# A change to a kernel

A Trainium2 kernel in raw Bass. Each change is traced through the code before it is run; then its result is given, and at the end why.

## The inputs

From the reference program:

~~~python
kernel_name = 'mk_decoder_preln_d1_seqx_r8_5bf762'
~~~

The reference program's inputs, by name, type and shape:

~~~text
x: float32 [32, 128, 128]
ctx_1024: float32 [32, 128, 128]
fside_Bx16xSxS2_0: float32 [32, 16, 128, 128]
fside_SxS2_0: float32 [128, 128]
mask_BxS2_bf0: bool [32, 128]
L0_attn_Wq: float32 [128, 128]
L0_attn_Wk: float32 [128, 128]
L0_attn_Wv: float32 [128, 128]
L0_attn_Wf: float32 [128, 256]
L0_attn_g_norm_w: float32 [32]
L0_attn_Wo: float32 [128, 128]
L0_xattn_Wq: float32 [128, 128]
L0_xattn_bq: float32 [128]
L0_xattn_Wk: float32 [128, 128]
L0_xattn_bk: float32 [128]
L0_xattn_Wv: float32 [128, 128]
L0_xattn_bv: float32 [128]
L0_xattn_Wo: float32 [128, 128]
L0_xattn_bo: float32 [128]
L0_ffn_wi: float32 [512, 128]
L0_ffn_bi: float32 [512]
L0_ffn_wo: float32 [128, 512]
L0_ffn_bo: float32 [128]
L0_ffn_lora_A: float32 [8, 16, 128]
L0_ffn_lora_B: float32 [8, 512, 16]
L0_ffn_gate_w: float32 [8, 128]
L0_ffn_gate_b: float32 [8]
~~~

## The kernel

This version passes the check below. Parts that the changes do not touch are left out, as marked.

~~~python
import concourse.bass as bass
from concourse import mybir
from contextlib import ExitStack
B, T, D = 32, 128, 128
GH, GK, GM = 4, 32, 64
XH, XD = 16, 8
XG = 4
NI = XH // XG
F, E, R = 512, 8, 16
FC = F // 128
PAIRS = B // 2
GROUP = 4
# ... lines 13 to 15 left out
GATE_DIV = 8.0
def need(engine, semaphore, count):
    if isinstance(count, int) and count <= 0:
        return
    engine.wait_ge(semaphore, count)
# ... lines 21 to 27 left out
def decoder(nc, x, ctx_in, fside, amask, kmask, g_wq, g_wk, g_wv, g_wf, g_norm, g_wo,
# ... lines 29 to 31 left out
    ALU, ACT, AX = mybir.AluOpType, mybir.ActivationFunctionType, mybir.AxisListType
    stack = ExitStack()
    with stack:
        def sb(name, shape, dt=fp32):
            return stack.enter_context(nc.sbuf_tensor(name, shape, dt))
        def sem(name):
            return stack.enter_context(nc.semaphore(name))
        X = sb("X", [128, B, D])
        ident = sb("ident", [128, 128])
        ones = sb("ones", [128, 128])
        minus_half = sb("minus_half", [128, 16])
# ... lines 43 to 51 left out
        g_norm_col = sb("g_norm_col", [128, 1])
        mask_a = sb("mask_a", [128, 128])
# ... lines 54 to 63 stand in the diff
        bk_col = sb("bk_col", [128, 1])
        bv_col = sb("bv_col", [128, 1])
# ... lines 66 to 84 left out
        before = sb("before", [128, E, E])
# ... lines 86 to 109 left out
        banks = stack.enter_context(nc.psum_tensor("banks", [128, 8, 512], fp32))
# ... lines 111 to 117 left out
        s_km = sem("key_mask_loaded")
# ... lines 119 to 129 left out
        def bank(i):
            return banks[:, i, :]
# ... lines 132 to 170 left out
        def fill(pool, *tiles):
            for tile, value in tiles:
                pool_step(pool, nc.gpsimd.memset(tile[:], value))
        def keep(pool, m, op, base, pattern, per_partition, other=0.0):
            pool_step(pool, nc.gpsimd.affine_select(out=m[:], in_=m[:], compare_op=op, fill=other, base=base,
                                                    pattern=pattern, channel_multiplier=per_partition))
        def in_block(pool, m, heads, width):
            keep(pool, m, ALU.is_ge, 0, [[-width, heads]], 1)
            keep(pool, m, ALU.is_ge, width - 1, [[width, heads]], -1)
        def setup_identity(pool):
            fill(pool, (minus_half, -0.5), (minus_one, -1.0), (slot_eps, GK * EPS), (eps_tile, EPS), (ident, 0.0))
# ... lines 182 to 192 stand in the diff
                keep(pool, rows, ALU.is_ge, GK - 1, [[GK, 2]], -1)
            pool.sem_inc(s_masks, 1)
# ... lines 195 to 244 left out
        def setup_vector_1(dve):
# ... lines 246 to 256 left out
            nc.vector.tensor_scalar(g_wo_sb[:], g_wo_raw[:], g_norm_col[:], float(GK) ** 0.5, ALU.mult,
                                    ALU.mult).then_inc(s_dconst, 1)
# ... lines 259 to 266 left out
        Ep = carve([128, 2, 2, 256])
        sp_ = carve([128, 2, 2, 256])
        spT = carve([128, 2, 2, 2, 128])
        vS = carve([128, 2, 2, 128])
# ... lines 271 to 287 stand in the diff
        LS = carve([128, 2, 512])
        sg = carve([128, 512])
        dec = carve([128, 2, 256])
# ... lines 291 to 307 stand in the diff
            def queries_keys_gates():
                need(pe, G["xT"], t + 1)
                need(pe, G["silu"], t)
                both = xT[:, par, :, :].rearrange("p b t -> p (b t)")
# ... lines 312 to 317 left out
            def decay_sums():
# ... lines 319 to 322 left out
                nc.tensor.matmul(bank(3), tri_centred[:], LS[:, 1, :], start=True, stop=True).then_inc(G["csum"], 1)
            def values():
                p, q = t - 1, 1 - par
                need(pe, G["s"], p + 1)
                for b in range(2):
                    last = nc.tensor.matmul(bank(3)[:, 128 * b:128 * b + 128], xT[:, q, b, :], g_wv_sb[:], start=True, stop=True)
                last.then_inc(G["vp"], 1)
            def s_turned():
# ... lines 331 to 337 stand in the diff
                        last = nc.tensor.transpose(bank(2)[:, 128 * i:128 * i + 128], sp_[:, q, b, 128 * c:128 * c + 128], ident[:])
                last.then_inc(G["sTp"], 1)
            def attention():
                p, q = t - 2, par
                need(pe, G["qbd"], p + 1)
                need(pe, G["shift"], p)
                for b in range(2):
                    for g in range(2):
                        rows = slice(64 * g, 64 * g + 64)
# ... lines 347 to 349 left out
            def slot_logits():
                p, q = t - 2, par
                need(pe, G["am"], p + 1)
                for b in range(2):
                    for h in range(GH):
                        last = nc.tensor.matmul(bank(4)[:, 256 * b + GM * h:256 * b + GM * h + GM], Am[:, 4 * (h // 2) + 2 * b + h % 2, :],
# ... lines 356 to 362 stand in the diff
                    for c in range(2):
                        i = 2 * b + c
                        last = nc.tensor.transpose(bank(7)[:, 128 * i:128 * i + 128], pp[:, b, 128 * c:128 * c + 128], ident[:])
                last.then_inc(G["ppTp"], 1)
            def slot_mix():
# ... lines 368 to 371 left out
                for b in range(2):
                    for c in range(2):
                        for half in range(2):
                            rows, i = slice(64 * half, 64 * half + 64), 2 * b + c
# ... lines 376 to 378 left out
            def outputs():
                p, q = t - 3, 1 - par
                need(pe, G["bm"], p + 1)
# ... lines 382 to 397 stand in the diff
                for b in range(2):
                    last = nc.tensor.matmul(bank(3)[:, 128 * b:128 * b + 128], onT[:, b, :], g_wo_sb[:], start=True, stop=True)
                last.then_inc(G["y"], 1)
# ... lines 401 to 411 stand in the diff
                slot_logits()
            if gate:
                queries_keys_gates()
            if mix:
                outputs()
# ... lines 417 to 424 stand in the diff
            need(act, G["neg"], p + 1)
            need(act, G["xTp"], p)
            for b in range(2):
                last = nc.scalar.activation(xn[:, b, :], X[:, 2 * p + b, :] if isinstance(p, int) else
# ... lines 429 to 435 stand in the diff
                nc.scalar.copy(xT[:, par, :, :], bank(2)[:, 0:256].rearrange("p (b t) -> p b t", b=2)).then_inc(G["xT"], 1)
# ... lines 437 to 440 left out
            def exps():
                need(act, G["abs"], t + 1)
                nc.scalar.activation(wk[:], wk[:], ACT.Exp, scale=-1.0).then_inc(G["exp1"], 1)
            def logs():
                need(act, G["exp1"], t + 1)
                nc.scalar.activation(wk[:], wk[:], ACT.Ln, bias=1.0).then_inc(G["ln"], 1)
            def sigmoids():
# ... lines 448 to 450 left out
                nc.scalar.activation(sg[:], LS[:, 0, :], ACT.Exp).then_inc(G["sig"], 1)
            def decays():
# ... lines 453 to 455 left out
                nc.scalar.activation(dec[:].rearrange("p b m -> p (b m)"), LS[:, 1, :], ACT.Exp, scale=1.0 / GATE_DIV).then_inc(G["dec"], 1)
            def decay_exps():
                p, q = t - 1, 1 - par
                need(act, G["csum"], p + 1)
                need(act, G["s"], p)
                need(act, G["pp"], p - 1)
# ... lines 462 to 472 stand in the diff
                need(act, G["b"], p - 1)
                nc.scalar.copy(spT[:, q, :, :, :].rearrange("p b c t -> p (b c t)"), bank(2)).then_inc(G["sT"], 1)
            def slot_exps():
# ... lines 476 to 507 stand in the diff
            if gate:
                exps()
            if mix:
# ... lines 511 to 523 stand in the diff
                nc.vector.bn_stats(stats[:, b, :], X[:, 2 * p + b, :]).then_inc(G["stats"], 1)
            need(dve, G["neg"], p)
# ... lines 526 to 532 stand in the diff
                need(dve, G["csum"], p)
# ... lines 534 to 537 left out
            def silu():
# ... lines 539 to 541 left out
                nc.vector.tensor_tensor(qkT[:, q, :, :, :].rearrange("p w b t -> p (w b t)"), bank(0), sg[:],
                                        ALU.mult).then_inc(G["silu"], 1)
            def slots():
# ... lines 545 to 548 left out
                nc.vector.scalar_tensor_tensor(sp_[:, q, :, :].rearrange("p b m -> p (b m)"),
                                               dec[:].rearrange("p b m -> p (b m)"), 1.0, bank(3),
                                               ALU.subtract, ALU.mult).then_inc(G["s"], 1)
            def causal_attention():
# ... lines 553 to 555 left out
                nc.vector.tensor_tensor(Am[:], banks[:, 4:6, :].rearrange("p a (h t) -> p (a h) t", t=128),
                                        bc(mask_a[:], 2 * GH), ALU.mult).then_inc(G["am"], 1)
            def slot_logits():
# ... lines 559 to 561 left out
                nc.vector.tensor_tensor(lgp, lgp, Ep[:, q, :, :].rearrange("p b (h m) -> p (b h) m", m=GM), ALU.mult).then_inc(G["lgts"], 1)
            def slot_maxima():
                p = t - 2
                lgp = bank(4).rearrange("p (h m) -> p h m", m=GM)
                need(dve, G["lgts"], p + 1)
                nc.vector.tensor_reduce(mx[:], lgp, AX.X, ALU.max).then_inc(G["mx"], 1)
                need(dve, G["mx"], p + 1)
# ... lines 569 to 588 stand in the diff
                x1 = X[:, bass.ds(2 * p, 2), :]
                nc.vector.tensor_tensor(x1, bank(3)[:, 0:256].rearrange("p (b d) -> p b d", b=2), x1, ALU.add).then_inc(G["x1"], 1)
# ... lines 591 to 598 left out
            if ahead:
                statistics()
            if intra:
                slot_logits()
# ... lines 603 to 612 stand in the diff
                log_sigmoid()
        def gsa_rstd(pool, p):
# ... lines 615 to 617 left out
            nc.gpsimd.tensor_tensor(lower[:, 0:2], meanvar[:, 0:2, 0], minus_one[:, 0:2], ALU.mult).then_inc(G["lower"], 1)
            nc.gpsimd.tensor_tensor(vareps[:, 0:2], meanvar[:, 0:2, 1], eps_tile[:, 0:2], ALU.add).then_inc(G["vareps"], 1)
            need(pool, G["lower"], p + 1)
            need(pool, G["vareps"], p + 1)
            need(pool, G["xn"], p)
# ... lines 623 to 629 stand in the diff
                need(pool, G["a"], p - 1)
                queries = qkT[:, q, 0, :, :][:, :, None, :].broadcast_to([128, 2, 2, 128])
                heads = head_mask[:, None, :, None].broadcast_to([128, 2, 2, 128])
                nc.gpsimd.tensor_tensor(qbd[:, q, :, :, :], queries, heads, ALU.mult).then_inc(G["qbd"], 1)
            def squares():
                p, q = t - 3, 1 - par
# ... lines 636 to 683 stand in the diff
            with engine.Fori(6, PAIRS - 2, 2) as t:
# ... lines 685 to 692 left out
        qx = sb("c_q", [128, 2, 128])
        kx = sb("c_k", [128, 128])
        VPAD = XG * (32 + XD)
        vp = sb("c_vpad", [128, 2, NI * VPAD])
# ... lines 697 to 699 left out
        kbd = carve([128, 2, XG, 128])
# ... lines 701 to 704 left out
        C = {n: sem("c_" + n) for n in (
            "stats", "aggr", "vareps", "rstd", "xn", "xbias", "Tp", "T", "qkp", "q", "k", "kbd", "cm", "fm",
            "sc", "tt", "ex", "pt", "ptD", "ptA", "vp", "v", "pv", "ln", "rc", "oT", "yp", "x2")}
# ... lines 708 to 712 left out
        def first_batches(n):
            return isinstance(n, int) and n < 2
        def score_bank(n, i):
            return bank((FIRST_BANKS if first_batches(n) else SCORE_BANKS)[i])
        def x_masks(dve, k, q):
            need(dve, C["fm"], 2 * k - 2)
            km = kmask_sb[:, bass.ds(k * T, T)]
            nc.vector.scalar_tensor_tensor(cm[:, q, :], km, -3.0e38, half_mask[:], ALU.mult, ALU.add).then_inc(C["cm"], 1)
        def x_biases(pool, k, m, q, half):
            heads = slice(HALF * half, HALF * half + HALF)
            need(pool, C["cm"], k + 1)
            need(pool, s_fs[q][half], 16 * (m + 1))
            need(pool, C["tt"], 4 * k - 6 + 2 * half)
            nc.gpsimd.tensor_tensor(fm[:, q, heads, :], fs[:, q, heads, :], bc(cm[:, q, :], HALF), ALU.add).then_inc(C["fm"], 1)
# ... lines 727 to 763 stand in the diff
            def weights_turned(i):
                need(pe, C["ex"], 4 * n + i + 1)
                if i == 1:
                    need(pe, C["ptA"], n)
# ... lines 768 to 772 left out
            def mix_values():
# ... lines 774 to 784 left out
            def project_out():
                need(pe, C["oT"], n)
# ... lines 787 to 816 stand in the diff
            def exps(batch, par, i):
                need(act, C["tt"], 4 * batch + i + 1)
                for h in range(XG * i, XG * i + XG):
                    last = nc.scalar.activation(P[:, par, h, :], P[:, par, h, :], ACT.Exp, bias=mn[:, par, h:h + 1], scale=-1.0)
                last.then_inc(C["ex"], 1)
            def inputs_turned():
                need(act, C["Tp"], n + 3)
                need(act, C["vp"], n + 1)
                nc.scalar.copy(xcT[:, q, :, :].rearrange("p w t -> p (w t)"), bank(0)[:, 0:256]).then_inc(C["T"], 1)
            def keys():
                need(act, C["qkp"], n + 3)
                need(act, C["kbd"], n + 2)
                nc.scalar.activation(kx[:], bank(0)[:, 128:256], ACT.Identity, bias=bk_col[:]).then_inc(C["k"], 1)
            def queries():
                need(act, C["qkp"], n + 3)
                need(act, C["sc"], 4 * n + 4)
                nc.scalar.activation(qx[:, q, :], bank(0)[:, 0:128], ACT.Identity, bias=bq_col[:],
                                     scale=0.5 * float(XD) ** -0.5).then_inc(C["q"], 1)
            def values():
                need(act, C["vp"], n + 2)
                need(act, C["pv"], n)
                dst = vp[:, o, :].rearrange("p (i j w) -> p i j w", i=NI, j=XG)[:, :, :, 0:XD]
                nc.scalar.copy(dst, bank(0)[:, 128:256].rearrange("p (i j d) -> p i j d", i=NI, j=XG)).then_inc(C["v"], 1)
            def denominator_logs():
                need(act, C["pv"], n)
                need(act, C["rc"], n - 1)
                nc.scalar.activation(log_den[:], bank(7)[:, 128:256], ACT.Ln).then_inc(C["ln"], 1)
            def denominators_inverted():
                need(act, C["ln"], n)
                need(act, C["oT"], n - 1)
                nc.scalar.activation(inv_den[:], log_den[:], ACT.Exp, scale=-1.0).then_inc(C["rc"], 1)
            def weights_turned():
# ... lines 849 to 873 stand in the diff
            n = 2 * m + q + k
            return X[:, n, :] if isinstance(n, int) else X[:, bass.ds(n, 1), :].rearrange("p a d -> p (a d)")
        def x_vector(dve, m, q, norm, project, scores, attend, finish):
            n = 2 * m + q
            o = 1 - q
            def score(i):
# ... lines 880 to 887 left out
                last.then_inc(C["tt"], 1)
# ... lines 889 to 896 left out
            def normalise():
                need(dve, C["rstd"], n + 4)
                need(dve, C["Tp"], n + 3)
                nc.vector.tensor_scalar(xn2[:], x_row(m, q, 3), meanvar[:, 0, 0:1], rstd[:, 0:1],
                                        ALU.subtract, ALU.mult).then_inc(C["xn"], 1)
            def weights_turned(i):
                need(dve, C["pt"], 4 * n + i + 1)
                need(dve, C["pv"], n - 1)
                nc.vector.tensor_copy(PTs[:, q, i, :], bank(2 + i % 2)).then_inc(C["ptD"], 1)
            def outputs():
                need(dve, C["rc"], n)
                need(dve, C["yp"], n - 1)
                nc.vector.tensor_tensor(oTs[:], bank(7)[:, 0:128], inv_den[:], ALU.mult).then_inc(C["oT"], 1)
            def add_to_stream():
# ... lines 911 to 941 stand in the diff
            def output_bias():
                need(pool, C["xn"], n + 3)
                nc.gpsimd.tensor_tensor(x_row(m, q, 2), x_row(m, q, 2), x_bias[:], ALU.add).then_inc(C["xbias"], 1)
            def roots():
                need(pool, C["aggr"], n + 4)
                need(pool, C["rstd"], n + 3)
                nc.gpsimd.tensor_tensor(vareps[:, 0:1], meanvar[:, 0, 1:2], eps_tile[:, 0:1], ALU.add).then_inc(C["vareps"], 1)
                need(pool, C["vareps"], n + 4)
                need(pool, C["xn"], n + 3)
                nc.gpsimd.tensor_tensor(rstd[:, 0:1], vareps[:, 0:1], minus_half[:, 0:1], ALU.pow).then_inc(C["rstd"], 1)
            def keys_apart():
                need(pool, C["k"], n + 3)
                need(pool, C["sc"], 4 * n + 4)
                nc.gpsimd.tensor_tensor(kbd[:, q, :, :], bc(kx[:], XG), inner(k_mask[:], 128), ALU.mult).then_inc(C["kbd"], 1)
            if isinstance(n, int) and n < 0:
                if norm:
                    roots()
                if project:
                    keys_apart()
                    output_bias()
                return
# ... lines 963 to 973 stand in the diff
        def x_loop(engine, step):
# ... lines 975 to 977 left out
        def x_loads(sp):
            def load(m, q):
# ... lines 980 to 982 left out
                bias = fside[bass.ds(n, 1)].rearrange("o h t s -> (o t) h s")
                for half in range(2):
                    heads = slice(HALF * half, HALF * half + HALF)
                    need(sp, C["fm"], 2 * n - 3 + half)
                    sp.dma_start(fs[:, q, heads, :], bias[:, heads, :]).then_inc(s_fs[q][half], 16)
# ... lines 988 to 1020 left out
        def f_tensor(pe, m, q, norm, route, expert):
            t = 2 * m + q
            def x_turned():
                need(pe, M["xn"], t + 1)
                need(pe, M["uT"], t)
                for b in range(GROUP):
                    last = nc.tensor.transpose(bank(1)[:, 128 * b:128 * b + 128], xn3[:, b, :], ident[:])
                last.then_inc(M["Tp"], 1)
# ... lines 1029 to 1090 left out
        def f_scalar(act, m, q, norm, route, expert):
# ... lines 1092 to 1097 left out
            def x_turned():
                need(act, M["Tp"], t + 1)
                need(act, M["x_low"], t - 1)
                nc.scalar.copy(xT3[:, q, :], bank(1)).then_inc(M["xT"], 1)
# ... lines 1102 to 1130 left out
        def f_vector(dve, m, q, norm, route, expert):
# ... lines 1132 to 1148 left out
            def normalise():
                need(dve, M["rstd"], t + 2)
                need(dve, M["Tp"], t + 1)
                src = x3(1)
                for b in range(GROUP):
                    last = nc.vector.tensor_scalar(xn3[:, b, :], src[:, b, :], meanvar[:, b, 0:1], rstd[:, b:b + 1],
                                                   ALU.subtract, ALU.mult)
                last.then_inc(M["xn"], 1)
# ... lines 1157 to 1160 left out
                step(nc.vector.tensor_reduce(rmx[:], lgt[:], AX.X, ALU.max), "mx")
# ... lines 1162 to 1173 left out
                step(nc.vector.tensor_tensor(beats[:], beats[:], ties[:], ALU.add), "sum")
# ... lines 1175 to 1237 left out
        def f_pool(pool, m, q, norm, route, expert):
            t = 2 * m + q
            def roots():
                need(pool, M["aggr"], GROUP * (t + 2))
                need(pool, M["rstd"], t + 1)
                nc.gpsimd.tensor_tensor(vareps[:], meanvar[:, :, 1], eps_tile[:, 0:GROUP], ALU.add).then_inc(M["vareps"], 1)
                need(pool, M["vareps"], t + 2)
                need(pool, M["xn"], t + 1)
                nc.gpsimd.tensor_tensor(rstd[:], vareps[:], minus_half[:, 0:GROUP], ALU.pow).then_inc(M["rstd"], 1)
# ... lines 1247 to 1252 left out
            def output_bias():
                need(pool, M["vs"], t + 1)
                need(pool, M["added"], t)
                nc.gpsimd.tensor_tensor(gated_bias[:], bc(f_bias[:], GROUP), inner(vs[:, q, :], 128), ALU.mult).then_inc(M["bias"], 1)
                need(pool, M["bias"], t + 1)
                x3 = X[:, bass.ds(GROUP * t, GROUP), :]
                nc.gpsimd.tensor_tensor(x3, x3, gated_bias[:], ALU.add).then_inc(M["added"], 1)
# ... lines 1260 to 1289 left out
        def _(pool):
            gsa = lambda *a: gsa_pool(pool, *a)
            cross = lambda *a: x_pool(pool, *a)
# ... lines 1293 to 1295 left out
            setup_slot_masks(pool)
# ... lines 1297 to 1311 stand in the diff
            pool.wait_ge(s_xw, XW)
            pool.wait_ge(s_wcopy, 6)
# ... lines 1314 to 1327 stand in the diff
            pool.wait_ge(C["xn"], B)
            f_peeled(experts, -1)
# ... lines 1330 to 1338 left out
        def _(act):
            gsa = lambda *a: gsa_scalar(act, *a)
            cross = lambda *a: x_scalar(act, *a)
# ... lines 1342 to 1351 left out
            for t in range(PAIRS - 2, PAIRS + 1):
                gsa_peeled(gsa, t)
            act.wait_ge(s_dconst, 5)
# ... lines 1355 to 1369 stand in the diff
            act.wait_ge(s_small, SMALL)
            act.wait_ge(G["x1"], PAIRS)
# ... lines 1372 to 1381 left out
        def _(dve):
            gsa = lambda *a: gsa_vector(dve, *a)
            cross = lambda *a: x_vector(dve, *a)
# ... lines 1385 to 1396 left out
            setup_vector_2(dve)
# ... lines 1398 to 1426 stand in the diff
                x_peeled(cross, n)
            dve.wait_ge(C["xn"], B)
            dve.wait_ge(C["x2"], 2 * GROUP)
# ... lines 1430 to 1440 left out
        def _(pe):
            gsa = lambda *a: gsa_tensor(pe, *a)
            cross = lambda *a: x_tensor(pe, *a)
# ... lines 1444 to 1457 left out
            for t in range(3, 6):
                gsa_peeled(gsa, t)
            gsa_loop(pe, gsa)
            for t in range(PAIRS - 2, PAIRS + 1):
# ... lines 1462 to 1486 stand in the diff
            f_peeled(experts, -1)
            for n in range(B - 2, B):
                x_peeled(cross, n)
            pe.wait_ge(C["tt"], 4 * B)
# ... lines 1491 to 1516 left out
~~~

## The check

Each version is built for the chip and then run in the instruction-level simulator with its race detector on. The run must end, and the outputs must be finite and agree with the reference within bounds. A version can fail by a data race, a semaphore race, a deadlock, NaN or inf, wrong values, a read of memory that it has not written, or a refusal by the build. The simulator fills memory that was never written with NaN and refuses most reads of bytes that still belong to an earlier tile.

## Change 1, to the kernel above

~~~diff
--- before.py
+++ after.py
@@ -54,10 +54,11 @@
         mask_b = sb("mask_b", [128, 128])
         tri_centred = sb("tri_centred", [128, 128])
         head_mask = sb("head_mask", [128, 2])
+        same_head = sb("same_head", [128, 128])
         neg_mean = sb("neg_mean", [128, GROUP])
         lower = sb("lower", [128, GROUP])
-        minus_one = sb("minus_one", [128, 16])
-        slot_eps = sb("slot_eps", [128, 16])
+        minus_one = sb("minus_one", [128, 2])
+        slot_eps = sb("slot_eps", [128, 1])
         x_wT = sb("x_wT", [128, 4, 128])
         bq_raw = sb("bq_raw", [128, 1])
         bq_col = sb("bq_col", [128, 1])
@@ -182,11 +183,15 @@
             keep(pool, ident, ALU.not_equal, 0, [[-1, 128]], 1, other=1.0)
             pool.sem_inc(s_ident, 1)
         def setup_slot_masks(pool):
-            fill(pool, (tri_centred, 1.0 / GATE_DIV), (head_mask, 1.0), (mask_a, -float(GK) ** -0.5), (mask_b, -1.0))
+            fill(pool, (tri_centred, 1.0 / GATE_DIV), (head_mask, 1.0), (same_head, 1.0), (mask_a, -float(GK) ** -0.5), (mask_b, -1.0))
             for m in (tri_centred, mask_a, mask_b):
                 keep(pool, m, ALU.is_ge, 0, [[1, 128]], -1)
             pool_step(pool, nc.gpsimd.tensor_scalar(tri_centred[0:T // 2, :], tri_centred[0:T // 2, :], -1.0 / GATE_DIV, None,
                                                     ALU.add))
+            for h in range(GH):
+                columns = same_head[:, GK * h:GK * h + GK]
+                keep(pool, columns, ALU.is_ge, -GK * h, [[0, GK]], 1)
+                keep(pool, columns, ALU.is_ge, GK * h + GK - 1, [[0, GK]], -1)
             for g in range(2):
                 rows = head_mask[64 * g:64 * g + 64, :]
                 keep(pool, rows, ALU.is_ge, 0, [[-GK, 2]], 1)
@@ -271,17 +276,15 @@
         Am = carve([128, 2 * GH, 128])
         lg = carve([128, 2 * GH, GM])
         mx = carve([128, 2 * GH])
-        rs = carve([128, 2, 2 * GH])
+        rs = carve([128, 2 * GH])
+        ri = carve([128, 2 * GH])
         pp = carve([128, 2, 256])
         ppT = carve([128, 2, 2, 2, 128])
         Bm = carve([128, 2 * GH, 128])
         un = carve([128, 2, 256])
         sq = carve([128, 256])
-        ss = carve([128, 2 * GH])
-        rt = carve([128, 2 * GH])
-        rr = carve([128, 2 * GH])
-        ss2 = carve([128, 2 * GH])
-        on = carve([128, 2 * GH, GK])
+        rt = carve([128, 256])
+        rr = carve([128, 256])
         onT = carve([128, 2, 128])
         late = at[0]
         wk = carve([128, 2, 512])
@@ -291,17 +294,17 @@
         G = {n: sem("g_" + n) for n in (
             "stats", "aggr", "vareps", "rstd", "lower", "neg", "xn", "xTp", "xT", "z", "abs", "exp1", "ln", "ls", "sig", "dec",
             "silu", "qbd", "csum", "eminus", "s", "sTp", "sT", "a", "am", "l", "vp", "v",
-            "lgts", "mx", "shift", "p", "sum", "pp", "ppTp", "ppT", "b", "bm", "o", "un", "sq", "ss", "rt", "rt1", "rt2", "r",
-            "on", "onTp", "onT", "y", "x1")}
+            "lgts", "mx", "shift", "p", "sum", "ri", "pe", "pp", "ppTp", "ppT", "b", "bm", "o", "un", "sq", "ss", "rt", "r",
+            "onT", "y", "x1")}
         def bc(ap, n):
             return ap[:, None, :].broadcast_to([128, n, ap.shape[1]])
         def inner(ap, n):
             return ap[:, :, None].broadcast_to([128, ap.shape[1], n])
-        def gsa_tensor(pe, t, par, gate, turn, intra, mix, finish, ahead, weigh=None):
+        def gsa_tensor(pe, t, par, gate, turn, intra, mix, finish, ahead):
             def x_turned():
                 need(pe, G["xn"], t + 1)
                 need(pe, G["sT"], t - 1)
-                need(pe, G["onT"], t - 3)
+                need(pe, G["rt"], t - 3)
                 for b in range(2):
                     last = nc.tensor.transpose(bank(2)[:, 128 * b:128 * b + 128], xn[:, b, :], ident[:])
                 last.then_inc(G["xTp"], 1)
@@ -331,7 +334,7 @@
                 p, q = t - 1, 1 - par
                 need(pe, G["s"], p + 1)
                 need(pe, G["xT"], upto(t + 1, PAIRS))
-                need(pe, G["onT"], t - 3)
+                need(pe, G["rt"], t - 3)
                 for b in range(2):
                     for c in range(2):
                         i = 2 * b + c
@@ -356,7 +359,7 @@
                                                 sp_[:, q, b, GM * h:GM * h + GM], start=True, stop=True)
                 last.then_inc(G["l"], 1)
             def weights_turned():
-                p = t - 2
+                p = t - 3
                 need(pe, G["pp"], p + 1)
                 need(pe, G["bm"], p)
                 for b in range(2):
@@ -382,16 +385,13 @@
                 need(pe, G["v"], p + 1)
                 for b in range(2):
                     for h in range(GH):
-                        last = nc.tensor.matmul(bank(6)[:, 128 * b + GK * h:128 * b + GK * h + GK], Bm[:, 4 * (h % 2) + 2 * b + h // 2, :],
-                                                vS[:, q, b, GK * h:GK * h + GK], start=True, stop=True)
+                        last = nc.tensor.matmul(bank(6)[GK * h:GK * h + GK, 128 * b:128 * b + 128], vS[:, q, b, GK * h:GK * h + GK],
+                                                Bm[:, 4 * (h % 2) + 2 * b + h // 2, :], start=True, stop=True)
                 last.then_inc(G["o"], 1)
-            def outputs_turned():
-                need(pe, G["on"], t - 3)
+            def square_sums():
+                need(pe, G["sq"], t - 3)
                 need(pe, G["sT"], upto(t - 1, PAIRS))
-                for b in range(2):
-                    last = nc.tensor.transpose(bank(2)[:, 128 * b:128 * b + 128],
-                                               on[:, GH * b:GH * b + GH, :].rearrange("p h v -> p (h v)"), ident[:])
-                last.then_inc(G["onTp"], 1)
+                nc.tensor.matmul(bank(2)[:, 0:256], same_head[:], sq[:], start=True, stop=True).then_inc(G["ss"], 1)
             def project_out():
                 need(pe, G["onT"], t - 3)
                 need(pe, G["v"], upto(t, PAIRS))
@@ -401,11 +401,13 @@
             if intra:
                 attention()
             if mix:
-                slot_mix()
+                weights_turned()
             if finish:
-                outputs_turned()
+                square_sums()
             if turn:
                 decay_sums()
+            if mix:
+                slot_mix()
             if gate:
                 x_turned()
             if intra:
@@ -417,8 +419,6 @@
             if turn:
                 s_turned()
                 values()
-            if intra if weigh is None else weigh:
-                weights_turned()
             if finish:
                 project_out()
         def gsa_normalise(act, p):
@@ -429,7 +429,7 @@
                                             X[:, bass.ds(2 * p + b, 1), :].rearrange("p a d -> p (a d)"),
                                             ACT.Identity, bias=neg_mean[:, b:b + 1], scale=rstd[:, b:b + 1])
             last.then_inc(G["xn"], 1)
-        def gsa_scalar(act, t, par, gate, turn, intra, mix, finish, ahead, weigh=None):
+        def gsa_scalar(act, t, par, gate, turn, intra, mix, finish, ahead):
             def x_turned():
                 need(act, G["xTp"], t + 1)
                 need(act, G["vp"], t - 1)
@@ -462,11 +462,6 @@
                 csum = bank(3).rearrange("p (b m) -> p b m", b=2)
                 nc.scalar.activation(Ep[:, q, :, :], csum, ACT.Exp)
                 nc.scalar.activation(csum, csum, ACT.Exp, scale=-1.0).then_inc(G["eminus"], 1)
-            def values():
-                p, q = t - 1, 1 - par
-                need(act, G["vp"], p + 1)
-                need(act, G["o"], p - 1)
-                nc.scalar.copy(vS[:, q, :, :], bank(3)[:, 0:256].rearrange("p (b v) -> p b v", b=2)).then_inc(G["v"], 1)
             def s_turned():
                 p, q = t - 1, 1 - par
                 need(act, G["sTp"], p + 1)
@@ -476,32 +471,34 @@
                 need(act, G["shift"], t - 1)
                 nc.scalar.activation(lg[:], lg[:], ACT.Exp).then_inc(G["p"], 1)
             def weights_turned():
-                p, q = t - 2, par
+                p, q = t - 3, 1 - par
                 need(act, G["ppTp"], p + 1)
                 need(act, G["b"], p - 1)
                 nc.scalar.copy(ppT[:, q, :, :, :].rearrange("p b c t -> p (b c t)"), bank(7)).then_inc(G["ppT"], 1)
             def outputs():
                 p, q = t - 3, 1 - par
                 need(act, G["o"], p + 1)
-                need(act, G["on"], p - 1)
+                need(act, G["onT"], p - 1)
                 nc.scalar.copy(un[:, q, :], bank(6)[:, 0:256]).then_inc(G["un"], 1)
-            def outputs_turned():
+            def roots():
                 p = t - 4
-                need(act, G["onTp"], p + 1)
-                need(act, G["y"], p)
-                nc.scalar.copy(onT[:].rearrange("p b t -> p (b t)"), bank(2)[:, 0:256]).then_inc(G["onT"], 1)
-            def normalise():
-                gsa_normalise(act, t + 1)
+                need(act, G["ss"], p + 1)
+                need(act, G["r"], p)
+                nc.scalar.activation(rt[:], bank(2)[:, 0:256], ACT.Ln, bias=slot_eps[:, 0:1]).then_inc(G["rt"], 1)
+                need(act, G["rt"], p + 1)
+                need(act, G["onT"], p)
+                nc.scalar.activation(rr[:], rt[:], ACT.Exp, scale=-0.5).then_inc(G["r"], 1)
             if turn:
                 sigmoids()
+            if mix:
+                weights_turned()
             if finish:
-                outputs_turned()
-            if gate:
-                x_turned()
+                roots()
             if turn:
                 decays()
                 decay_exps()
             if gate:
+                x_turned()
                 absolutes()
             if intra:
                 slot_exps()
@@ -511,13 +508,10 @@
                 outputs()
             if turn:
                 s_turned()
-                values()
             if gate:
                 logs()
-            if intra if weigh is None else weigh:
-                weights_turned()
             if ahead:
-                normalise()
+                gsa_normalise(act, t + 1)
         def gsa_stats(dve, p):
             need(dve, G["aggr"], 2 * p)
             for b in range(2):
@@ -526,7 +520,7 @@
             hold(dve, G["stats"], 2 * p + 2, s_passed)
             for b in range(2):
                 nc.vector.bn_aggr(meanvar[:, b, :], stats[:, b, :]).then_inc(G["aggr"], 1)
-        def gsa_vector(dve, t, par, gate, turn, intra, mix, finish, ahead, sums=None, squares=None):
+        def gsa_vector(dve, t, par, gate, turn, intra, mix, finish, ahead):
             def log_sigmoid():
                 p = t
                 need(dve, G["ln"], p + 1)
@@ -569,20 +563,24 @@
                 need(dve, G["pp"], p)
                 nc.vector.tensor_tensor(lg[:], lgp, inner(mx[:], GM), ALU.subtract).then_inc(G["shift"], 1)
             def slot_sums():
-                p, q = t - 2, par
+                p = t - 2
                 need(dve, G["p"], p + 1)
-                nc.vector.tensor_reduce(rs[:, q, :], lg[:], AX.X, ALU.add).then_inc(G["sum"], 1)
+                need(dve, G["ri"], p)
+                nc.vector.tensor_reduce(rs[:], lg[:], AX.X, ALU.add).then_inc(G["sum"], 1)
+                need(dve, G["sum"], p + 1)
+                need(dve, G["pp"], p)
+                nc.vector.reciprocal(ri[:], rs[:]).then_inc(G["ri"], 1)
             def causal_mix():
                 p = t - 3
                 need(dve, G["b"], p + 1)
                 need(dve, G["o"], p)
                 nc.vector.tensor_tensor(Bm[:], banks[:, 6:8, :].rearrange("p a (h t) -> p (a h) t", t=128),
                                         bc(mask_b[:], 2 * GH), ALU.mult).then_inc(G["bm"], 1)
-            def mean_squares():
-                p = t - 3
-                need(dve, G["sq"], p + 1)
-                need(dve, G["rt2"], p)
-                nc.vector.tensor_reduce(ss[:], sq[:].rearrange("p (h v) -> p h v", v=GK), AX.X, ALU.add).then_inc(G["ss"], 1)
+            def values():
+                p, q = t - 1, 1 - par
+                need(dve, G["vp"], p + 1)
+                need(dve, G["o"], p - 1)
+                nc.vector.tensor_copy(vS[:, q, :, :], bank(3)[:, 0:256].rearrange("p (b v) -> p b v", b=2)).then_inc(G["v"], 1)
             def add_to_stream():
                 p = t - 4
                 need(dve, G["y"], p + 1)
@@ -603,10 +601,10 @@
                 slot_maxima()
             if turn:
                 slots()
-            if intra if sums is None else sums:
+            if intra:
                 slot_sums()
-            if mix if squares is None else squares:
-                mean_squares()
+            if turn:
+                values()
             if finish:
                 add_to_stream()
             if gate:
@@ -623,7 +621,7 @@
             nc.gpsimd.tensor_tensor(rstd[:, 0:2], vareps[:, 0:2], minus_half[:, 0:2], ALU.pow).then_inc(G["rstd"], 1)
             need(pool, G["rstd"], p + 1)
             nc.gpsimd.tensor_tensor(neg_mean[:, 0:2], lower[:, 0:2], rstd[:, 0:2], ALU.mult).then_inc(G["neg"], 1)
-        def gsa_pool(pool, t, par, gate, turn, intra, mix, finish, ahead, norms=None):
+        def gsa_pool(pool, t, par, gate, turn, intra, mix, finish, ahead):
             def heads_apart():
                 p, q = t - 1, 1 - par
                 need(pool, G["silu"], p + 1)
@@ -636,48 +634,33 @@
                 need(pool, G["un"], p + 1)
                 need(pool, G["ss"], p)
                 nc.gpsimd.tensor_tensor(sq[:], un[:, q, :], un[:, q, :], ALU.mult).then_inc(G["sq"], 1)
-            def floors():
-                p, q = t - 3, 1 - par
-                need(pool, G["sum"], p + 1)
-                need(pool, G["rt2"], p)
-                nc.gpsimd.tensor_tensor(rt[:], rs[:, q, :], rs[:, q, :], ALU.mult).then_inc(G["rt"], 1)
-                need(pool, G["rt"], p + 1)
-                nc.gpsimd.tensor_tensor(rt[:], rt[:], slot_eps[:, 0:2 * GH], ALU.mult).then_inc(G["rt1"], 1)
-            def root():
-                p = t - 3
-                need(pool, G["ss"], p + 1)
-                need(pool, G["rt1"], p + 1)
-                need(pool, G["r"], p)
-                nc.gpsimd.tensor_tensor(ss2[:], rt[:], ss[:], ALU.add).then_inc(G["rt2"], 1)
-                need(pool, G["rt2"], p + 1)
-                need(pool, G["on"], p)
-                nc.gpsimd.tensor_tensor(rr[:], ss2[:], minus_half[:, 0:2 * GH], ALU.pow).then_inc(G["r"], 1)
             def outputs_normalised():
-                p, q = t - 3, 1 - par
+                p, q = t - 4, par
                 need(pool, G["r"], p + 1)
-                need(pool, G["onTp"], p)
-                nc.gpsimd.tensor_tensor(on[:], un[:, q, :].rearrange("p (h v) -> p h v", v=GK), inner(rr[:], GK),
-                                        ALU.mult).then_inc(G["on"], 1)
+                need(pool, G["y"], p)
+                nc.gpsimd.tensor_tensor(onT[:].rearrange("p b t -> p (b t)"), un[:, q, :], rr[:], ALU.mult).then_inc(G["onT"], 1)
             def slot_weights():
                 p, q = t - 2, par
                 need(pool, G["p"], p + 1)
                 need(pool, G["ppTp"], p)
                 nc.gpsimd.tensor_tensor(pp[:].rearrange("p b m -> p (b m)"), lg[:].rearrange("p h m -> p (h m)"),
-                                        Ep[:, q, :, :].rearrange("p b m -> p (b m)"), ALU.mult).then_inc(G["pp"], 1)
+                                        Ep[:, q, :, :].rearrange("p b m -> p (b m)"), ALU.mult).then_inc(G["pe"], 1)
+                need(pool, G["pe"], p + 1)
+                need(pool, G["ri"], p + 1)
+                slots = pp[:].rearrange("p b (h m) -> p (b h) m", m=GM)
+                nc.gpsimd.tensor_tensor(slots, slots, inner(ri[:], GM), ALU.mult).then_inc(G["pp"], 1)
             def roots_ahead():
                 gsa_rstd(pool, t + 1)
             if ahead:
                 roots_ahead()
             if turn:
                 heads_apart()
+            if finish:
+                outputs_normalised()
             if intra:
                 slot_weights()
             if mix:
                 squares()
-            if mix if norms is None else norms:
-                floors()
-                root()
-                outputs_normalised()
         def gsa_peeled(tick, t):
             tick(t, t % 2, *(0 <= t - k < PAIRS for k in (0, 1, 2, 3, 4, -1)))
         def gsa_loop(engine, tick):
@@ -727,37 +710,33 @@
         def x_tensor(pe, m, q, norm, project, scores, attend, finish):
             n = 2 * m + q
             o = 1 - q
-            def score(i):
+            def all_scores():
                 need(pe, C["q"], n + 2)
                 need(pe, C["kbd"], n + 2)
-                if isinstance(n, int) and n < 2:
-                    need(pe, C["tt"], 4 * n + 4)
-                else:
-                    need(pe, C["tt"], 4 * n + i + 1)
+                need(pe, C["tt"], 4 * n + 4)
                 if first_batches(n + 1):
                     need(pe, C["v"], n + 1)
-                    if project and i == 0:
-                        need(pe, C["T"], n + 3)
-                rows = slice(32 * i, 32 * i + 32)
-                nc.tensor.matmul(score_bank(n + 1, i), qx[rows, o, :], kbd[rows, o, :, :].rearrange("p j s -> p (j s)"),
-                                 start=True, stop=True).then_inc(C["sc"], 1)
+                for i in range(NI):
+                    rows = slice(32 * i, 32 * i + 32)
+                    nc.tensor.matmul(score_bank(n + 1, i), qx[rows, o, :], kbd[rows, o, :, :].rearrange("p j s -> p (j s)"),
+                                     start=True, stop=True).then_inc(C["sc"], 1)
             def inputs_turned():
                 need(pe, C["xn"], n + 3)
                 need(pe, s_ctx[q], 16 * (m + 2))
                 need(pe, C["x2"], n - 1)
                 need(pe, C["v"], n + 1)
+                if first_batches(n + 1):
+                    need(pe, C["tt"], 4 * n + 5)
                 nc.tensor.transpose(bank(0)[:, 0:128], xn2[:], ident[:])
                 nc.tensor.transpose(bank(0)[:, 128:256], ctxb[:, q, :], ident[:]).then_inc(C["Tp"], 1)
             def queries_keys():
                 need(pe, C["T"], n + 3)
-                if first_batches(n + 1):
-                    need(pe, C["tt"], 4 * n + 5)
                 for w in range(2):
                     last = nc.tensor.matmul(bank(0)[:, 128 * w:128 * w + 128], x_wT[:, w, :], xcT[:, q, w, :], start=True, stop=True)
                 last.then_inc(C["qkp"], 1)
             def values():
                 if project:
-                    need(pe, C["k"], n + 3)
+                    need(pe, C["q"], n + 3)
                 else:
                     need(pe, C["x2"], n - 1)
                 nc.tensor.matmul(bank(0)[:, 128:256], xcT[:, o, 1, :], x_wT[:, 2, :], start=True, stop=True).then_inc(C["vp"], 1)
@@ -787,30 +766,25 @@
                 need(pe, C["x2"], n - 1)
                 need(pe, C["v"], n + 2 if scores else min(n + 1, B))
                 nc.tensor.matmul(bank(0)[:, 0:128], oTs[:], x_wT[:, 3, :], start=True, stop=True).then_inc(C["yp"], 1)
+            if scores:
+                all_scores()
             if project:
                 inputs_turned()
-            if scores:
-                score(0)
-                score(1)
             if attend:
                 weights_turned(0)
+            if finish:
+                mix_values()
             if project:
                 queries_keys()
-            if finish:
-                mix_values()
+            if attend:
+                weights_turned(1)
             if scores:
                 values()
             if attend:
-                weights_turned(1)
                 weights_turned(2)
-            if scores:
-                score(2)
+                weights_turned(3)
             if finish:
                 project_out()
-            if scores:
-                score(3)
-            if attend:
-                weights_turned(3)
         def x_scalar(act, m, q, norm, project, scores, attend, finish):
             n = 2 * m + q
             o = 1 - q
@@ -849,25 +823,22 @@
                 need(act, C["pt"], 4 * n + 4)
                 need(act, C["pv"], n - 1)
                 nc.scalar.copy(PTs[:, q, 3, :], bank(3)).then_inc(C["ptA"], 1)
+            if attend:
+                exps(n, q, 1)
             if project:
                 inputs_turned()
             if attend:
-                exps(n, q, 1)
-            if project:
-                queries()
-                keys()
-            if attend:
                 exps(n, q, 2)
+                exps(n, q, 3)
             if finish:
                 denominator_logs()
-            if scores:
-                values()
-            if finish:
                 denominators_inverted()
-            if attend:
-                exps(n, q, 3)
+            if project:
+                keys()
+                queries()
             if scores:
                 exps(n + 1, o, 0)
+                values()
             if attend:
                 weights_turned()
         def x_row(m, q, k):
@@ -911,31 +882,31 @@
                 need(dve, C["yp"], n)
                 need(dve, C["xbias"], n)
                 nc.vector.tensor_tensor(x_row(m, q, -1), bank(0)[:, 0:128], x_row(m, q, -1), ALU.add).then_inc(C["x2"], 1)
-            if attend:
-                weights_turned(0)
+            if project and not (isinstance(n, int) and n < 0):
+                x_masks(dve, n + 2, q)
             if norm:
                 statistics()
             if scores:
                 score(0)
+            if attend:
+                weights_turned(0)
             if norm:
                 aggregates()
-            if project and not (isinstance(n, int) and n < 0):
-                x_masks(dve, n + 2, q)
             if scores:
                 score(1)
+                score(2)
             if finish:
                 outputs()
             if attend:
                 weights_turned(1)
+            if scores:
+                score(3)
             if norm:
                 normalise()
             if finish:
                 add_to_stream()
             if attend:
                 weights_turned(2)
-            if scores:
-                score(2)
-                score(3)
         def x_pool(pool, m, q, norm, project, scores, attend, finish):
             n = 2 * m + q
             o = 1 - q
@@ -963,11 +934,13 @@
             biases = scores and not (isinstance(n, int) and n < 1)
             if biases:
                 x_biases(pool, n + 1, m + q, o, 0)
+            if project:
+                output_bias()
+            if biases:
                 x_biases(pool, n + 1, m + q, o, 1)
             if norm:
                 roots()
             if project:
-                output_bias()
                 keys_apart()
         def x_peeled(step, n):
             step(n // 2, n % 2, *(0 <= n + k < B for k in (3, 2, 1, 0, -1)))
@@ -1297,15 +1270,15 @@
             gsa_peeled(gsa, 0)
             setup_lora(pool)
             setup_constants(pool)
-            for t in range(1, 6):
+            for t in range(1, 4):
                 gsa_peeled(gsa, t)
-            x_biases(pool, 0, 0, 0, 0)
-            x_biases(pool, 0, 0, 0, 1)
+            for t in range(4, 6):
+                gsa_peeled(gsa, t)
+                x_biases(pool, 0, 0, 0, t - 4)
             gsa_loop(pool, gsa)
-            gsa_peeled(gsa, PAIRS - 2)
-            x_biases(pool, 1, 0, 1, 0)
-            x_biases(pool, 1, 0, 1, 1)
-            gsa_peeled(gsa, PAIRS - 1)
+            for t in range(PAIRS - 2, PAIRS):
+                gsa_peeled(gsa, t)
+                x_biases(pool, 1, 0, 1, t - PAIRS + 2)
             pool.wait_ge(G["xn"], PAIRS)
             x_peeled(cross, -3)
             gsa_peeled(gsa, PAIRS)
@@ -1314,14 +1287,10 @@
             pool.wait_ge(s_dconst, 5)
             pool.wait_ge(G["s"], PAIRS)
             pool.wait_ge(G["silu"], PAIRS)
-            x_peeled(cross, -2)
-            gsa(PAIRS + 1, 1, False, False, True, True, False, False, False)
-            x_peeled(cross, -1)
-            gsa(PAIRS + 1, 1, False, False, False, False, False, False, True)
-            gsa(PAIRS + 2, 0, False, False, False, True, False, False, False)
-            x_peeled(cross, 0)
-            gsa(PAIRS + 2, 0, False, False, False, False, False, False, True)
-            x_peeled(cross, 1)
+            for k in range(4):
+                x_peeled(cross, k - 2)
+                if k < 3:
+                    gsa_peeled(gsa, PAIRS + 1 + k)
             x_loop(pool, cross)
             for n in range(B - 4, B - 2):
                 x_peeled(cross, n)
@@ -1355,15 +1324,10 @@
             act.wait_ge(s_xw, XW)
             act.wait_ge(G["s"], PAIRS)
             act.wait_ge(G["silu"], PAIRS)
-            x_peeled(cross, -2)
-            gsa(PAIRS + 1, 1, False, False, True, True, True, False, False)
-            x_peeled(cross, -1)
-            gsa(PAIRS + 1, 1, False, False, False, False, False, False, True)
-            gsa(PAIRS + 2, 0, False, False, False, True, False, False)
-            x_peeled(cross, 0)
-            gsa(PAIRS + 2, 0, False, False, False, False, True, False)
-            x_peeled(cross, 1)
-            gsa_peeled(gsa, PAIRS + 3)
+            for k in range(4):
+                x_peeled(cross, k - 2)
+                if k < 3:
+                    gsa_peeled(gsa, PAIRS + 1 + k)
             x_loop(act, cross)
             for n in range(B - 4, B - 2):
                 x_peeled(cross, n)
@@ -1398,29 +1362,24 @@
             gsa_peeled(gsa, 2)
             dve.wait_ge(s_x[3], 16)
             gsa_peeled(gsa, 3)
+            dve.wait_ge(s_km, 16)
+            for k in range(2):
+                x_masks(dve, k, k)
             dve.wait_ge(s_x[4], 16)
             dve.wait_ge(s_x[5], 16)
             for t in range(4, 6):
                 gsa_peeled(gsa, t)
-            dve.wait_ge(s_km, 16)
-            x_masks(dve, 0, 0)
             gsa_loop(dve, gsa)
-            x_masks(dve, 1, 1)
             for t in range(PAIRS - 2, PAIRS):
                 gsa_peeled(gsa, t)
             dve.wait_ge(G["xn"], PAIRS)
             dve.wait_ge(G["x1"], 2)
             x_peeled(cross, -3)
             gsa_peeled(gsa, PAIRS)
-            x_peeled(cross, -2)
-            gsa(PAIRS + 1, 1, False, False, True, True, True, False, False, False)
-            x_peeled(cross, -1)
-            gsa(PAIRS + 1, 1, False, False, False, False, False, False, True, True)
-            gsa(PAIRS + 2, 0, False, False, False, True, False, False, False, False)
-            x_peeled(cross, 0)
-            gsa(PAIRS + 2, 0, False, False, False, False, True, False, False, True)
-            x_peeled(cross, 1)
-            gsa_peeled(gsa, PAIRS + 3)
+            for k in range(4):
+                x_peeled(cross, k - 2)
+                if k < 3:
+                    gsa_peeled(gsa, PAIRS + 1 + k)
             dve.wait_ge(G["x1"], PAIRS)
             x_loop(dve, cross)
             for n in range(B - 4, B - 2):
@@ -1462,25 +1421,20 @@
                 gsa_peeled(gsa, t)
             pe.wait_ge(G["silu"], PAIRS)
             x_peeled(cross, -2)
-            gsa(PAIRS + 1, 1, False, False, True, True, True, False, False)
+            gsa_peeled(gsa, PAIRS + 1)
             pe.wait_ge(G["shift"], PAIRS)
             x_peeled(cross, -1)
-            gsa(PAIRS + 1, 1, False, False, False, False, False, False, True)
-            gsa(PAIRS + 2, 0, False, False, False, True, False, False)
-            pe.wait_ge(G["onT"], PAIRS - 2)
-            pe.wait_ge(G["x1"], PAIRS - 2)
+            gsa_peeled(gsa, PAIRS + 2)
+            pe.wait_ge(G["rt"], PAIRS - 1)
+            pe.wait_ge(G["x1"], PAIRS - 1)
             x_peeled(cross, 0)
             pe.wait_ge(C["ptD"], 3)
             pe.wait_ge(C["ptA"], 1)
-            gsa(PAIRS + 2, 0, False, False, False, False, True, False)
+            gsa_peeled(gsa, PAIRS + 3)
             pe.wait_ge(G["un"], PAIRS)
-            pe.wait_ge(G["onT"], PAIRS - 1)
-            pe.wait_ge(G["x1"], PAIRS - 1)
+            pe.wait_ge(G["rt"], PAIRS)
+            pe.wait_ge(G["x1"], PAIRS)
             x_peeled(cross, 1)
-            pe.wait_ge(C["ptD"], 6)
-            pe.wait_ge(C["ptA"], 2)
-            gsa_peeled(gsa, PAIRS + 3)
-            pe.wait_ge(G["x1"], PAIRS)
             x_loop(pe, cross)
             for n in range(B - 4, B - 2):
                 x_peeled(cross, n)
~~~

### Trace

1. Hunks in order.
- Tensors: `same_head` [128,128] added; `minus_one` becomes [128,2], `slot_eps` [128,1].
- `setup_slot_masks`: fill and cut `same_head`.
- Carves: `rs` single, `ri` added, `ss`, `ss2`, `on` removed, `rt` and `rr` [128,256].
- Semaphores: `ri`, `pe` added; `on`, `onTp`, `rt1`, `rt2` removed.
- PE gsa: `weights_turned` moves to p = t-3; `slot_mix` later; outputs transposed into bank 6; `square_sums` in bank 2.
- ACT gsa: `values` leaves, `roots` arrives. DVE gsa: reciprocal, `values`. Pool gsa: two-step `pp`, `onT` written directly.
- Cross phase: `all_scores` first on PE; orders change on ACT, DVE, Pool.
- Drivers: `x_biases`, `x_masks` and the tail ticks are rearranged.

2. Is the arithmetic the same? The old code formed un/sqrt(sum un² + rs²·GK·EPS). The new one scales `pp` by 1/rs first, so the floor is the constant `slot_eps` = GK·EPS. `roots` computes exp(-0.5·ln(ss+eps)); `g_wo_sb` still carries sqrt(GK). For h = 3, the two `keep` calls leave partitions 96..127 in columns 96..127, so the mask is block diagonal. The matmul gives every row its head's sum. This agrees.

3. Is the transposed output legal and laid out right? `bank(6)[GK * h:GK * h + GK, 128 * b:...]` receives vS.T @ Bm, which is [32 v, 128 t]. Starts are 0, 32, 64, 96, which the Trainium skill's TensorE page allows for column tiles. The two b share a quadrant, each with `start=True`; the second clears bits but not data, and nothing accumulates. All 128 partitions of columns 0..255 are filled before `un` copies them. `project_out` wants lhsT [hv, t], and `onT` is exactly that without a transpose.

4. Are the narrowed tensors read too wide? Printed reads are `minus_one[:, 0:2]` and `slot_eps[:, 0:1]`; both fit. The old 16-wide read of `slot_eps` is removed. `slot_eps` and `same_head` are written by Pool setup, long before the tick-4 reads; the chain sq → ss → roots carries Pool's order to PE and ACT.

5. Bank 2, tick t = 8. `square_sums` (p=4) waits sq 5 and sT 7, so `s_turned` of 6 has been evacuated. `x_turned` (8) waits rt 5, which follows the Ln read of bank 2. `s_turned` (7) waits xT 9. All three writers wait for the previous reader. The Exp into `rr` reads `rt`, not PSUM, so waiting on rt suffices.

6. Banks 6 and 7, t = 8. `weights_turned` (p=5) waits pp 6 and bm 5, so the DVE read of pair 4 is over. ACT copies bank 7 into `ppT[:, 1]` after ppTp 6 and b 4. `slot_mix` opens in left-out, unchanged lines; outputs still wait bm 6 before reusing bank 6. `pp` itself is single: Pool at tick 8 (p=6) waits ppTp 6, meaning pair 5 has been turned. No overwrite is seen.

7. Bank 3 and `vS`. DVE `values` waits vp 8 at t = 8 and o 6, so outputs of pair 5 have finished with `vS[:, 1]`. PE issues those outputs before `values`, so no cycle. `project_out` waits v 8, now incremented by DVE after its bank 3 read. PE and DVE do not meet on the bank.

8. The new single buffers.
- `ri`: written after sum p+1 and pp p, so Pool has used the previous one. Pool multiplies after pe p+1 and ri p+1.
- `rs`: the next reduce waits ri p, the reader's own increment.
- `lg`: overwritten after pp p, which follows pe, ri and hence sum.
- `rt`: waits r p. `rr`: waits onT p. `onT`: waits y p.
- `un[:, q]`: waits onT p-1, after both the square and the multiply in Pool order.
- `sq`: waits ss p.

9. Can a gsa tick lock? At t, PE needs pp(t-3) and sq(t-4) from Pool's tick t-1. ACT then has ppTp and ss, feeding ppT and r. PE reaches `x_turned`; ACT passes `decay_exps` because `decay_sums` precedes `queries_keys_gates`, which waits for `xT`. `xT` releases gates, then abs and `slot_exps`; DVE's `slot_sums` has `shift` behind it already. Pool waits r, then ri, then un, in an order ACT and DVE can feed. DVE `values` precedes `add_to_stream`, as `project_out` requires. No cycle.

10. Cross phase, first batches. The old guards (`C["T"]` before score 0, `tt` 4n+5 before `queries_keys`) suggest that `FIRST_BANKS` puts score 0 in bank 0; its definition is left out. Does the new order overwrite it? At n = 0, `all_scores` waits q 2, kbd 2, tt 4 and v 1, so the bank 0 projections are read. `inputs_turned` then waits `need(pe, C["tt"], 4 * n + 5)`, i.e. 5, after DVE's score 0. That guard moved with the reordering. DVE's score 0 depends on biases already made, so it does not lock.

11. `values` on PE now waits q n+3 rather than k. ACT runs `keys()` then `queries()`, and the skill calls ACT's queue strict FIFO, so the later increment covers the bank 0 128:256 read as well. `project_out` waits v n+2, issued after both.

12. Middle cross tick, n = 10. PE needs tt 44 and ex 41 from tick 9. ACT runs `exps` 1, T 13, `exps` 2 and 3, then pv 10 from `mix_values`, which PE reaches after one transpose. DVE `outputs` gets rc 10 before pt 42 is needed; PE's `weights_turned(1)` needs T 13 only. `roots` precedes `keys_apart` on Pool, so `normalise` obtains rstd 14. `x_masks` for batch 12 waits fm 22, both halves of batch 10. `output_bias` waits xn 13 from tick 9. No cycle; the last trips only drop stages.

13. Tail, with PAIRS = 16. All engines use x(-2), gsa 17, x(-1), gsa 18, x(0), gsa 19, x(1). PE waits shift 16 before x(-1), freeing banks 4 and 5. Before x(0), rt 15 and x1 15 free banks 2 and 3. Before gsa 19, ptD 3 and ptA 1 cover batch 0's four tiles. Before x(1), un 16, rt 16 and x1 16 free banks 6, 2 and 3. ACT's weights of pair 15 come in gsa 18, after Pool's pp in gsa 17.

14. Early masks: `x_masks(dve, 1, 1)` now precedes the loop. `kmask_sb` is covered by `s_km` 16. `half_mask`'s writer is left out; if it is in `setup_constants`, tick 3's statistics wait neg 4, produced by Pool's tick 2 after that setup. Space: the carve grows 896 bytes and the named tensors about 400. The arena bound is left out, so no total can be formed; both phases' late regions shift with `late`.

15. The forecast is a pass. The riskiest new access is the early bank 0 scores followed by `inputs_turned`, closed by the `tt` 4n+5 wait; bank 2 reuse is closed by the rt waits. Residual risk lies in the unseen arena size and left-out waits.

Verdict before the run: it passes the check (chance of passing: 85 in 100).

### Result

The version passed the check. It also gave the right result on a Trainium2 chip.

## Why change 1 passed

A near version failed with a data race:

~~~text
PsumBankConflict: PSUM bank conflict (core 0): DVE READ(banks) and the earlier PE WRITE(banks) both use PSUM bank 0, partitions 0-31, and nothing orders them: the earlier instruction is PE instruction #895 and engine DVE is only synchronized with PE instructions through #889.
Prior Instruction I-4690 :  PE Matmult out=[dt.float32@banks_set+128:[[4096, 128], [1, 128]]] in=[dt.float32@ident_set:[[128, 128], [1, 128]], dt.float32@c_ctx_set:[[256, 128], [1, 128]]] start_tensor_calc=True stop_tensor_calc=True is_transpose=True tile_size=(128, 128) tile_position=(0, 0)  update:S[c_Tp]++1
[cut]
~~~

From that version to this one:

~~~diff
--- before.py
+++ after.py
@@ -1382,6 +1382,4 @@
                     gsa_peeled(gsa, PAIRS + 1 + k)
             dve.wait_ge(G["x1"], PAIRS)
-            for n in range(0, 2):
-                x_peeled(cross, n)
             x_loop(dve, cross)
             for n in range(B - 4, B - 2):
~~~

The riskiest place is the cross-phase handover on bank 0, where PE transposes, projects, forms the output and, in the first batches, likely scores. Every wait there is an absolute count, such as `need(dve, C["yp"], n)` or `need(pe, C["tt"], 4 * n + 5)`. It holds only if each engine runs each batch once. On DVE `for k in range(4): x_peeled(cross, k - 2)` runs n = -2, -1, 0, 1, and `x_loop(dve, cross)` follows.

The near version kept `for n in range(0, 2): x_peeled(cross, n)` after that loop, so DVE ran n = 0 and 1 twice. The repeated waits were met by counts from the first pass, so they held DVE for nothing new. The repeated increments also put `tt` ahead for PE.

The message fits: DVE reads bank 0 and nothing orders that read against the write of PE #895, the `ctxb` transpose of `inputs_turned` that increments `c_Tp`, since DVE is synchronized only through #889. The DVE read is not named; likely `score(0)` or `add_to_stream`. The rule comes from the code's counts and the message; the Trainium skill's PSUM page says that a PE write and a DVE read on one bank and quadrant collide on the chip. The near version on a chip: not run.

The trace in hindsight. The forecast was right. Step 13 decided it: it counts the drivers as x(-2), x(-1), x(0), x(1) once each, though without asking what a repeat would do.

Step 4 is false: "The old 16-wide read of `slot_eps`" was `slot_eps[:, 0:2 * GH]`, 8 wide.

Step 12 is false twice. "`weights_turned(1)` needs T 13 only": it also waits ex 42 and ptA 10 at n = 10; ACT issues `exps(n, q, 1)` first, so this still closes. "PE reaches after one transpose": `all_scores`, the two transposes of `inputs_turned` and `weights_turned(0)` precede `mix_values`.

Steps 6, 10 and 14 rested partly on left-out lines: bank 6's and 7's opening waits, `FIRST_BANKS`, the writer of `half_mask` and the arena. The pass settles these for the simulator, and the correct chip result agrees.

To carry over. When peeled trips are regrouped across engines that wait on absolute counts, list every trip number each engine runs, with its stages, and check that each stage of a trip occurs once. A repeated trip finds its waits already met and raises counts that other engines rely on.
